# Attention pipeline rework: exponentials and weight splits run two blocks ahead, q/k rows regrouped so stack DMAs merge, and the x rounding of later images moved from GpSimd to the Scalar engine

A Trainium2 kernel in raw Bass, reviewed for correctness before it was run.

## The reference

~~~python
import numpy as np
import jax
import jax.numpy as jnp
def _softmax(x, axis=-1):
    return jax.nn.softmax(x, axis=axis)
def _gelu(x):
    return jax.nn.gelu(x, approximate=True)
def _silu(x):
    return jax.nn.silu(x)
def _sigmoid(x):
    return jax.nn.sigmoid(x)
def _layernorm(x, axis=-1, eps=1e-05):
    m = jnp.mean(x, axis=axis, keepdims=True)
    v = jnp.var(x, axis=axis, keepdims=True)
    return (x - m) / jnp.sqrt(v + eps)
def _scatter_add(tgt, idx, src, axis=0):
    return tgt.at[idx].add(src)
def _segment_sum(src, seg, n):
    return jax.ops.segment_sum(src, seg, n)
kernel_name = 'mk_conv_seq_d1_conv_nchw512_r2_c1aab3'
def setup_inputs(seed: int=0):
    np.random.seed(seed)
    _w = jnp.asarray
    def _rec_inputs():
        import jax
        import jax.numpy as jnp
        _gk = jax.random.key(seed)
        x = 7.22e-05 + 1 * jax.random.normal(jax.random.fold_in(_gk, 1), (4, 256, 32, 32), jnp.float32)
        return x
    x = _rec_inputs()
    def _L0_conv_setup():
        import jax, jax.numpy as jnp
        import numpy as np
        C = 256
        CQK = C // 8
        key = jax.random.key(seed)
        ks = jax.random.split(key, 7)
        s = 0.02
        x = jax.random.normal(ks[0], (4, C, 32, 32), dtype=jnp.float32)
        Wq = jax.random.normal(ks[1], (CQK, C), dtype=jnp.float32) * s
        bq = jnp.zeros((CQK,), dtype=jnp.float32)
        Wk = jax.random.normal(ks[2], (CQK, C), dtype=jnp.float32) * s
        bk = jnp.zeros((CQK,), dtype=jnp.float32)
        Wv = jax.random.normal(ks[3], (C, C), dtype=jnp.float32) * s
        bv = jnp.zeros((C,), dtype=jnp.float32)
        return {'x': x, 'Wq': Wq, 'bq': bq, 'Wk': Wk, 'bk': bk, 'Wv': Wv, 'bv': bv}
    _L0_conv_all = _L0_conv_setup()
    _L0_conv_in = {k: v for k, v in _L0_conv_all.items() if k in ('Wq', 'bq', 'Wk', 'bk', 'Wv', 'bv')}
    del _L0_conv_all
    return {'x': x, 'L0_conv_Wq': _L0_conv_in['Wq'], 'L0_conv_bq': _L0_conv_in['bq'], 'L0_conv_Wk': _L0_conv_in['Wk'], 'L0_conv_bk': _L0_conv_in['bk'], 'L0_conv_Wv': _L0_conv_in['Wv'], 'L0_conv_bv': _L0_conv_in['bv']}
def reference(x, L0_conv_Wq, L0_conv_bq, L0_conv_Wk, L0_conv_bk, L0_conv_Wv, L0_conv_bv):
    import jax
    import jax.numpy as jnp
    def _L0_conv_ref(x, Wq, bq, Wk, bk, Wv, bv):
        import jax, jax.numpy as jnp
        import numpy as np
        C = 256
        CQK = C // 8
        B, Cc, W, H = x.shape
        N = W * H
        xf = x.reshape(B, Cc, N)
        q = jnp.einsum('oc,bcn->bon', Wq, xf) + bq[None, :, None]
        k = jnp.einsum('oc,bcn->bon', Wk, xf) + bk[None, :, None]
        v = jnp.einsum('oc,bcn->bon', Wv, xf) + bv[None, :, None]
        scores = jnp.einsum('bqi,bqj->bij', q, k)
        attn = jax.nn.softmax(scores, axis=-1)
        out = jnp.einsum('bcj,bij->bci', v, attn)
        return out.reshape(B, Cc, W, H) + x
    def _gn(v, G=32, eps=1e-05):
        B_, C_, H_, W_ = v.shape
        g = v.reshape(B_, G, C_ // G, H_, W_)
        m = jnp.mean(g, axis=(2, 3, 4), keepdims=True)
        s = jnp.var(g, axis=(2, 3, 4), keepdims=True)
        return ((g - m) / jnp.sqrt(s + eps)).reshape(v.shape)
    def _ln_c(v, eps=1e-06):
        m = jnp.mean(v, axis=1, keepdims=True)
        s = jnp.var(v, axis=1, keepdims=True)
        return (v - m) / jnp.sqrt(s + eps)
    def _ln_t(v, eps=1e-05):
        m = jnp.mean(v, axis=-1, keepdims=True)
        s = jnp.var(v, axis=-1, keepdims=True)
        return (v - m) / jnp.sqrt(s + eps)
    def _to_tokens(v):
        B_, C_, H_, W_ = v.shape
        return v.reshape(B_, C_, H_ * W_).transpose(0, 2, 1)
    def _from_tokens(t, like):
        B_, C_, H_, W_ = like.shape
        return t.transpose(0, 2, 1).reshape(B_, C_, H_, W_)
    x = _L0_conv_ref(x, L0_conv_Wq, L0_conv_bq, L0_conv_Wk, L0_conv_bk, L0_conv_Wv, L0_conv_bv)
    return x
_drawn_inputs = setup_inputs
def setup_inputs(seed=0):
    import zlib
    import numpy as np
    out = dict(_drawn_inputs(seed))
    spreads = {'L0_conv_bq': (0.0, 0.8), 'L0_conv_bk': (0.0, 0.8), 'L0_conv_bv': (0.0, 0.1)}
    factors = {'L0_conv_Wq': 4.268, 'L0_conv_Wk': 4.042, 'L0_conv_Wv': 3.241}
    for name, (base, spread) in spreads.items():
        noise = np.random.default_rng([zlib.crc32(name.encode()), seed]).standard_normal(out[name].shape)
        drawn = base * np.exp(spread * noise) if base else spread * noise
        out[name] = jnp.asarray(drawn.astype(out[name].dtype))
    for name, factor in factors.items():
        out[name] = (out[name] * factor).astype(out[name].dtype)
    return out
~~~

## The kernel before

This version passed the check below.

~~~python
from contextlib import ExitStack
import concourse.bass as bass
from concourse import mybir
def nonlocal_attention(nc, x, wqk_t, bias_qk, wv_t, bv, out):
    fp32 = mybir.dt.float32
    fp32r = mybir.dt.float32r
    ALU = mybir.AluOpType
    ACT = mybir.ActivationFunctionType
    AX = mybir.AxisListType
    P = 128
    BATCH, C, N = x.shape
    CQK = C // 8
    CT = C // P
    HALF = N // 2
    JT = N // P
    TH = JT // 2
    PER = 2 * JT
    RING = 4
    SHIFT = 3 * CQK
    K_A = SHIFT
    K_B = SHIFT + 2
    DMA = 16
    HI, LO = 0, 1
    x_v = x.rearrange("b (t p) n -> b p t n", p=P)
    out_v = out.rearrange("b (t p) n -> b p t n", p=P)
    ctx = ExitStack()
    with ctx:
        def sb(name, shape, dt=fp32):
            return ctx.enter_context(nc.sbuf_tensor(name, shape, dt))
        def sem(name):
            return ctx.enter_context(nc.semaphore(name))
        x_sb = sb("x_sb", [P, BATCH, CT, N])
        x_hi = sb("x_hi", [P, CT, N], fp32r)
        x_lo = sb("x_lo", [P, CT, N], fp32r)
        wqk = sb("wqk", [P, CT, P])
        wqk_hi = sb("wqk_hi", [P, CT, P], fp32r)
        wqk_lo = sb("wqk_lo", [P, CT, P], fp32r)
        wv = sb("wv", [P, CT, C])
        wv_hi = sb("wv_hi", [P, CT, C], fp32r)
        wv_lo = sb("wv_lo", [P, CT, C], fp32r)
        bias = sb("bias", [P, 1])
        lo_rows = sb("lo_rows", [P, 1])
        lo_bias = sb("lo_bias", [P, 1])
        bv_sb = sb("bv_sb", [P, CT])
        eye = sb("eye", [P, P])
        eye_r = sb("eye_r", [P, P], fp32r)
        ones = sb("ones", [P, N])
        qk_cut = sb("qk_cut", [P, N], fp32r)
        qk_parts = sb("qk_parts", [P, N], fp32r)
        q_a = sb("q_a", [P, N], fp32r)
        k_a = sb("k_a", [P, N], fp32r)
        q_b = sb("q_b", [P, N], fp32r)
        k_b = sb("k_b", [P, N], fp32r)
        v_hi = sb("v_hi", [P, JT, C], fp32r)
        v_lo = sb("v_lo", [P, JT, C], fp32r)
        dump = sb("dump", [P, 2, N])
        negmax = sb("negmax", [P, JT])
        rowsum = sb("rowsum", [P, JT])
        logsum = sb("logsum", [P, JT])
        shift = sb("shift", [P, JT])
        shift_parts = sb("shift_parts", [P, JT, 2], fp32r)
        w_full = sb("w_full", [P, RING, HALF])
        w_hi = sb("w_hi", [P, RING, HALF], fp32r)
        w_lo = sb("w_lo", [P, RING, HALF], fp32r)
        o_sb = sb("o_sb", [P, 2, CT, HALF])
        acc = [ctx.enter_context(nc.psum_tensor(f"acc{c}", [P, HALF], fp32)) for c in range(CT)]
        st = [ctx.enter_context(nc.psum_tensor(f"st{i}", [P, HALF], fp32)) for i in range(2)]
        slot = [ctx.enter_context(nc.psum_tensor(f"slot{i}", [P, N], fp32)) for i in range(2)]
        x0_in = [sem("x0_in0"), sem("x0_in1")]
        x_in = sem("x_in")
        wqk_in = sem("wqk_in")
        wv_in = sem("wv_in")
        small_in = sem("small_in")
        consts = sem("consts")
        eye_made = sem("eye_made")
        wcut = sem("wcut")
        wsplit = sem("wsplit")
        x_cut = sem("x_cut")
        x_split = sem("x_split")
        qk_ready = sem("qk_ready")
        qk_cut_done = sem("qk_cut_done")
        qk_split = sem("qk_split")
        a_in = [sem("a_in0"), sem("a_in1")]
        qb_in = [sem("qb_in0"), sem("qb_in1")]
        kb_in = [sem("kb_in0"), sem("kb_in1")]
        scores_ready = sem("scores_ready")
        negmax_ready = sem("negmax_ready")
        rowsum_ready = sem("rowsum_ready")
        logsum_ready = sem("logsum_ready")
        shift_full = sem("shift_full")
        shift_cut = sem("shift_cut")
        shift_ready = sem("shift_ready")
        row_ready = sem("row_ready")
        row_put = sem("row_put")
        v_ready = sem("v_ready")
        v_cut = sem("v_cut")
        v_split = sem("v_split")
        st_ready = sem("st_ready")
        exp_done = sem("exp_done")
        w_cut = sem("w_cut")
        w_split = sem("w_split")
        av_done = sem("av_done")
        acc_read = sem("acc_read")
        out_sent = [sem("out_sent0"), sem("out_sent1")]
        sp_passed = sem("sp_passed")
        pool_passed = sem("pool_passed")
        PRE = RING
        def cols(h):
            return slice(h * HALF, (h + 1) * HALF)
        block = ctx.enter_context(nc.Block())
        @block.sync
        def _(sp):
            for h in range(2):
                sp.sem_inc(out_sent[h], 1)
            sp.dma_start(wqk[:, :, :], wqk_t.rearrange("(t p) m -> p t m", p=P)).then_inc(wqk_in, DMA)
            for h in range(2):
                sp.dma_start(x_sb[:, 0, :, cols(h)], x_v[0, :, :, cols(h)]).then_inc(x0_in[h], DMA)
            sp.dma_start(wv[:, :, :], wv_t.rearrange("(t p) m -> p t m", p=P)).then_inc(wv_in, DMA)
            def stack(dst, row, src_row, h, done):
                sp.dma_start(dst[row * CQK:(row + 1) * CQK, cols(h)].bitcast(fp32),
                             qk_parts[src_row * CQK:(src_row + 1) * CQK, cols(h)].bitcast(fp32)).then_inc(done, DMA)
            def q_stack(dst, h, done):
                for row, src in enumerate((0, 2, 0)):
                    stack(dst, row, src, h, done)
            def k_stack(dst, h, done):
                for row, src in enumerate((1, 1, 3)):
                    stack(dst, row, src, h, done)
            def wait(done, count):
                sp.wait_ge(done, count)
                sp.sem_inc(sp_passed, 1)
            def stacks_a(b, first):
                for h in range(2):
                    wait(qk_split, 2 * b + h + 1)
                    if h == 0 and not first:
                        wait(scores_ready, JT * b)
                    q_stack(q_a, h, a_in[h])
                    k_stack(k_a, h, a_in[h])
            stacks_a(0, True)
            for h in range(2):
                q_stack(q_b, h, qb_in[h])
                k_stack(k_b, h, kb_in[h])
            def send(b, h):
                wait(acc_read, 2 * (2 * b + h) + 3)
                sp.dma_start(out_v[b, :, :, cols(h)], o_sb[:, h, :, :]).then_inc(out_sent[h], DMA)
            with sp.Fori(0, BATCH - 1) as b:
                stacks_a(b + 1, False)
                wait(st_ready, PER * b + JT)
                q_stack(q_b, 0, qb_in[0])
                send(b, 0)
                wait(st_ready, PER * b + JT + TH)
                k_stack(k_b, 0, kb_in[0])
                wait(st_ready, PER * b + PER)
                k_stack(k_b, 1, kb_in[1])
                q_stack(q_b, 1, qb_in[1])
                send(b, 1)
            send(BATCH - 1, 0)
            send(BATCH - 1, 1)
            for h in range(2):
                sp.wait_ge(out_sent[h], DMA * BATCH + 1)
        @block.gpsimd
        def _(pool):
            pool.dma_start(bias[:, :], bias_qk).then_inc(small_in, DMA)
            pool.dma_start(bv_sb[:, :], bv).then_inc(small_in, DMA)
            nc.gpsimd.memset(eye[:, :], 0.0).then_inc(eye_made, 1)
            pool.wait_ge(eye_made, 1)
            nc.gpsimd.affine_select(out=eye[:, :], in_=eye[:, :], compare_op=ALU.not_equal, fill=1.0,
                                    base=0, pattern=[[-1, P]], channel_multiplier=1).then_inc(eye_made, 1)
            for b in range(1, BATCH):
                pool.dma_start(x_sb[:, b, :, :], x_v[b]).then_inc(x_in, DMA)
                pool.wait_ge(x_in, DMA * b)
            with pool.Fori(0, BATCH - 1) as b:
                for h in range(2):
                    if h == 0:
                        pool.wait_ge(v_ready, 2 * b + 2)
                        pool.sem_inc(pool_passed, 1)
                    nc.gpsimd.tensor_copy(x_hi[:, :, cols(h)], x_sb[:, b + 1, :, cols(h)]).then_inc(x_cut, 1)
                for h in range(2):
                    pool.wait_ge(x_cut, 2 * b + h + 3)
                    pool.sem_inc(pool_passed, 1)
                    nc.gpsimd.tensor_tensor(x_lo[:, :, cols(h)], x_sb[:, b + 1, :, cols(h)],
                                            x_hi[:, :, cols(h)].bitcast(fp32), ALU.subtract).then_inc(x_split, 1)
        @block.scalar
        def _(act):
            act.preload_act_table_set("natural_log_exp_and_others")
            act.wait_ge(wqk_in, DMA)
            nc.scalar.activation(wqk_hi[:, :, :], wqk[:, :, :], ACT.Copy).then_inc(wcut, 1)
            for h in range(2):
                act.wait_ge(x0_in[h], DMA)
                nc.scalar.activation(x_hi[:, :, cols(h)], x_sb[:, 0, :, cols(h)], ACT.Copy).then_inc(x_cut, 1)
            act.wait_ge(wv_in, DMA)
            nc.scalar.activation(wv_hi[:, :, :], wv[:, :, :], ACT.Copy).then_inc(wcut, 1)
            act.wait_ge(eye_made, 2)
            nc.scalar.activation(eye_r[:, :], eye[:, :], ACT.Copy).then_inc(wcut, 1)
            act.wait_ge(consts, 3)
            nc.scalar.activation(k_b[SHIFT:K_B, :], ones[SHIFT:K_B, :], ACT.Copy).then_inc(wcut, 1)
            def cut_qk(b, h, first):
                act.wait_ge(qk_ready, 2 * b + h + 1)
                if first:
                    act.wait_ge(wsplit, 3)
                nc.scalar.activation(qk_cut[:, cols(h)], slot[h][:, 0:HALF], ACT.Identity,
                                     bias=lo_bias[:, :], scale=lo_rows[:, :]).then_inc(qk_cut_done, 1)
            def sum_exp(T, t):
                act.wait_ge(negmax_ready, T + 1)
                nc.scalar.activation(dump[:, t % 2, :], slot[(t + 1) % 2 if t < TH else t % 2][:, :], ACT.Exp,
                                     bias=negmax[:, t:t + 1], accum_out=rowsum[:, t:t + 1]).then_inc(rowsum_ready, 1)
            def log_sums(b, h):
                act.wait_ge(rowsum_ready, JT * b + TH * h + TH)
                nc.scalar.activation(logsum[:, TH * h:TH * h + TH], rowsum[:, TH * h:TH * h + TH],
                                     ACT.Ln).then_inc(logsum_ready, 1)
            def put_rows(b, h):
                act.wait_ge(row_ready, 2 * b + h + 1)
                nc.scalar.activation(q_b[SHIFT:K_B, cols(h)], slot[0][0:2, 0:HALF], ACT.Copy).then_inc(row_put, 1)
            def cut_v(b, g, first):
                act.wait_ge(v_ready, 2 * b + g + 1)
                if not first:
                    act.wait_ge(av_done, PRE + PER * (b - 1) + JT + TH * g + TH)
                nc.scalar.activation(v_hi[:, TH * g:TH * g + TH, :],
                                     slot[1][:, :].rearrange("p (j c) -> p j c", c=C), ACT.Copy).then_inc(v_cut, 1)
            def exp(n, j):
                act.wait_ge(st_ready, n + 1)
                act.wait_ge(w_split, n + 1)
                nc.scalar.activation(w_full[:, j % RING, :], st[j % 2][:, :], ACT.Exp).then_inc(exp_done, 1)
            for h in range(2):
                cut_qk(0, h, True)
            for t in range(TH):
                sum_exp(t, t)
            log_sums(0, 0)
            cut_v(0, 0, True)
            put_rows(0, 0)
            cut_v(0, 1, True)
            def unit(b, h, more):
                n = PER * b + JT * h
                nh = 1 - h
                nb = b + h
                scores = more or h == 0
                for j in range(JT):
                    exp(n + j, j)
                    if j < TH and scores:
                        sum_exp(JT * nb + TH * nh + j, TH * nh + j)
                    if j == TH - 1 and scores:
                        log_sums(nb, nh)
                    if h == 0 and more and j in (TH, TH + 1):
                        cut_qk(b + 1, j - TH, False)
                    if h == 1 and more and j == TH + 1:
                        cut_v(b + 1, 0, False)
                    if j == JT - 2 and scores:
                        put_rows(nb, nh)
                    if h == 1 and more and j == JT - 1:
                        cut_v(b + 1, 1, False)
            with act.Fori(0, BATCH - 1) as b:
                unit(b, 0, True)
                unit(b, 1, True)
            unit(BATCH - 1, 0, False)
            unit(BATCH - 1, 1, False)
        @block.vector
        def _(dve):
            dve.sem_inc(w_split, PRE)
            nc.vector.memset(lo_rows[0:2 * CQK, :], 0.0).then_inc(consts, 1)
            nc.vector.memset(lo_rows[2 * CQK:4 * CQK, :], 1.0).then_inc(consts, 1)
            nc.vector.memset(ones[SHIFT:SHIFT + 32, :], 1.0).then_inc(consts, 1)
            dve.wait_ge(wcut, 1)
            nc.vector.tensor_tensor(wqk_lo[:, :, :], wqk[:, :, :], wqk_hi[:, :, :].bitcast(fp32),
                                    ALU.subtract).then_inc(wsplit, 1)
            for h in range(2):
                dve.wait_ge(x_cut, h + 1)
                nc.vector.tensor_tensor(x_lo[:, :, cols(h)], x_sb[:, 0, :, cols(h)],
                                        x_hi[:, :, cols(h)].bitcast(fp32), ALU.subtract).then_inc(x_split, 1)
            dve.wait_ge(wcut, 2)
            nc.vector.tensor_tensor(wv_lo[:, :, :], wv[:, :, :], wv_hi[:, :, :].bitcast(fp32),
                                    ALU.subtract).then_inc(wsplit, 1)
            dve.wait_ge(small_in, 2 * DMA)
            dve.wait_ge(consts, 2)
            nc.vector.tensor_tensor(lo_bias[:, :], bias[:, :], lo_rows[:, :], ALU.mult).then_inc(wsplit, 1)
            def split_qk(b, h, first):
                dve.wait_ge(qk_cut_done, 2 * b + h + 1)
                if not first:
                    dve.wait_ge(qb_in[h], 3 * DMA * b)
                    dve.wait_ge(kb_in[h], 3 * DMA * b)
                nc.vector.scalar_tensor_tensor(out=qk_parts[:, cols(h)], in0=slot[h][:, 0:HALF], scalar=bias[:, :],
                                               in1=qk_cut[:, cols(h)].bitcast(fp32), op0=ALU.add, op1=ALU.subtract).then_inc(qk_split, 1)
            def row_max(T, t):
                dve.wait_ge(scores_ready, T + 1)
                nc.vector.tensor_reduce(out=negmax[:, t:t + 1], in_=slot[(t + 1) % 2 if t < TH else t % 2][:, :],
                                        op=ALU.max, axis=AX.X, negate=True).then_inc(negmax_ready, 1)
            def shifts(b, h, step):
                part = slice(TH * h, TH * h + TH)
                if step == 0:
                    dve.wait_ge(logsum_ready, 2 * b + h + 1)
                    nc.vector.tensor_tensor(shift[:, part], negmax[:, part], logsum[:, part],
                                            ALU.subtract).then_inc(shift_full, 1)
                elif step == 1:
                    dve.wait_ge(shift_full, 2 * b + h + 1)
                    nc.vector.tensor_copy(shift_parts[:, part, HI], shift[:, part]).then_inc(shift_cut, 1)
                else:
                    dve.wait_ge(shift_cut, 2 * b + h + 1)
                    nc.vector.tensor_tensor(shift_parts[:, part, LO], shift[:, part],
                                            shift_parts[:, part, HI].bitcast(fp32), ALU.subtract).then_inc(shift_ready, 1)
            def split_v(b, g):
                dve.wait_ge(v_cut, 2 * b + g + 1)
                part = slice(TH * g, TH * g + TH)
                nc.vector.tensor_tensor(v_lo[:, part, :], slot[1][:, :].rearrange("p (j c) -> p j c", c=C),
                                        v_hi[:, part, :].bitcast(fp32), ALU.subtract).then_inc(v_split, 1)
            def cut_w(n, j):
                dve.wait_ge(exp_done, n + 1)
                dve.wait_ge(av_done, n + 1)
                nc.vector.tensor_copy(w_hi[:, j % RING, :], w_full[:, j % RING, :]).then_inc(w_cut, 1)
            def split_w(n, j):
                dve.wait_ge(w_cut, n + 1)
                nc.vector.tensor_tensor(w_lo[:, j % RING, :], w_full[:, j % RING, :],
                                        w_hi[:, j % RING, :].bitcast(fp32), ALU.subtract).then_inc(w_split, 1)
            def finish(b, h, c):
                dve.wait_ge(av_done, PRE + PER * b + JT * h + JT)
                if c == 0:
                    dve.wait_ge(out_sent[h], DMA * b + 1)
                nc.vector.scalar_tensor_tensor(out=o_sb[:, h, c, :], in0=acc[c][:, :], scalar=bv_sb[:, c:c + 1],
                                               in1=x_sb[:, b, c, cols(h)], op0=ALU.add, op1=ALU.add).then_inc(acc_read, 1)
            for h in range(2):
                split_qk(0, h, True)
            for t in range(TH):
                row_max(t, t)
            for step in range(3):
                shifts(0, 0, step)
            split_v(0, 0)
            split_v(0, 1)
            def unit(b, h, more):
                n = PER * b + JT * h
                nh = 1 - h
                nb = b + h
                scores = more or h == 0
                for j in range(JT):
                    cut_w(n + j, j)
                    if j < TH and scores:
                        row_max(JT * nb + TH * nh + j, TH * nh + j)
                    split_w(n + j, j)
                    if h == 0 and more and j in (TH, TH + 1):
                        split_qk(b + 1, j - TH, False)
                    if h == 1 and more and j == TH + 1:
                        split_v(b + 1, 0)
                    if TH <= j < TH + 3 and scores:
                        shifts(nb, nh, j - TH)
                for c in range(CT):
                    finish(b, h, c)
                if h == 1 and more:
                    split_v(b + 1, 1)
            with dve.Fori(0, BATCH - 1) as b:
                unit(b, 0, True)
                unit(b, 1, True)
            unit(BATCH - 1, 0, False)
            unit(BATCH - 1, 1, False)
        @block.tensor
        def _(pe):
            pe.sem_inc(av_done, PRE)
            pe.sem_inc(acc_read, 1)
            def group(dst, terms):
                for i, (lhs, rhs) in enumerate(terms):
                    last = nc.tensor.matmul(dst, lhs, rhs, start=(i == 0), stop=(i == len(terms) - 1))
                return last
            def project_qk(b, h, first):
                if first:
                    pe.wait_ge(wsplit, 1)
                    pe.wait_ge(x_split, h + 1)
                else:
                    pe.wait_ge(x_split, 2 * b + h + 1)
                    pe.wait_ge(rowsum_ready, JT * (b - 1) + JT - 1 + h)
                terms = [(w[:, c, :], xs[:, c, cols(h)]) for c in range(CT)
                         for w, xs in ((wqk_hi, x_hi), (wqk_lo, x_hi), (wqk_hi, x_lo))]
                group(slot[h][:, 0:HALF], terms).then_inc(qk_ready, 1)
            def scores(T, t):
                dst = slot[(t + 1) % 2 if t < TH else t % 2]
                for h in range(2):
                    last = nc.tensor.matmul(dst[:, cols(h)], q_a[0:K_A, t * P:(t + 1) * P], k_a[0:K_A, cols(h)],
                                            start=True, stop=True)
                last.then_inc(scores_ready, 1)
            def project_v(b, g):
                for jj in range(TH):
                    px = slice((TH * g + jj) * P, (TH * g + jj + 1) * P)
                    terms = [(xs[:, c, px], w[:, c, :]) for c in range(CT)
                             for xs, w in ((x_hi, wv_hi), (x_hi, wv_lo), (x_lo, wv_hi))]
                    last = group(slot[1][:, jj * C:(jj + 1) * C], terms)
                last.then_inc(v_ready, 1)
            def rows(b, h, first):
                pe.wait_ge(shift_ready, 2 * b + h + 1)
                for t in range(TH):
                    last = nc.tensor.matmul(slot[0][0:2, t * P:(t + 1) * P], shift_parts[:, TH * h + t, :], eye_r[:, :],
                                            start=True, stop=True)
                last.then_inc(row_ready, 1)
            def scores_t(b, h, j):
                if j == 0:
                    pe.wait_ge(row_put, 2 * b + h + 1)
                    pe.wait_ge(qb_in[h], 3 * DMA * (b + 1))
                    if h == 0:
                        pe.wait_ge(kb_in[0], 3 * DMA * (b + 1))
                if j == TH and h == 0:
                    pe.wait_ge(kb_in[1], 3 * DMA * (b + 1))
                nc.tensor.matmul(st[j % 2][:, :], k_b[0:K_B, j * P:(j + 1) * P], q_b[0:K_B, cols(h)],
                                 start=True, stop=True).then_inc(st_ready, 1)
            def weigh_v(b, h, j):
                n = PER * b + JT * h + j
                r = j % RING
                if h == 0 and j in (0, TH):
                    pe.wait_ge(v_split, 2 * b + 1 + j // TH)
                pe.wait_ge(w_cut, n + 1)
                for c in range(CT):
                    ch = slice(c * P, (c + 1) * P)
                    for v in (v_hi, v_lo):
                        nc.tensor.matmul(acc[c][:, :], v[:, j, ch], w_hi[:, r, :],
                                         start=(j == 0 and v is v_hi), stop=False)
                pe.wait_ge(w_split, PRE + n + 1)
                for c in range(CT):
                    ch = slice(c * P, (c + 1) * P)
                    last = nc.tensor.matmul(acc[c][:, :], v_hi[:, j, ch], w_lo[:, r, :], start=False, stop=(j == JT - 1))
                last.then_inc(av_done, 1)
            for h in range(2):
                project_qk(0, h, True)
            for h in range(2):
                pe.wait_ge(a_in[h], 6 * DMA)
            pe.wait_ge(qk_split, 2)
            for t in range(TH):
                if t >= 2:
                    pe.wait_ge(rowsum_ready, t - 1)
                scores(t, t)
            pe.wait_ge(wsplit, 2)
            pe.wait_ge(rowsum_ready, TH - 1)
            project_v(0, 0)
            pe.wait_ge(wcut, 4)
            pe.wait_ge(rowsum_ready, TH)
            rows(0, 0, True)
            pe.wait_ge(v_split, 1)
            project_v(0, 1)
            for j in range(2):
                scores_t(0, 0, j)
            def unit(b, h, more):
                n = PER * b + JT * h
                nh = 1 - h
                nb = b + h
                has_scores = more or h == 0
                for j in range(JT):
                    if j < TH and has_scores:
                        T = JT * nb + TH * nh + j
                        if j == 0 and h == 0:
                            pe.wait_ge(row_put, 2 * b + 1)
                        elif j == 1 and h == 0:
                            pe.wait_ge(v_split, 2 * b + 2)
                        elif j == 0:
                            for half in range(2):
                                pe.wait_ge(a_in[half], 6 * DMA * (b + 2))
                            pe.wait_ge(qk_split, 2 * b + 4)
                        elif j == 1:
                            pe.wait_ge(row_put, 2 * b + 2)
                        else:
                            pe.wait_ge(rowsum_ready, T - 1)
                        scores(T, TH * nh + j)
                    if h == 0 and more and j in (TH, TH + 1):
                        project_qk(b + 1, j - TH, False)
                    if h == 1 and more and j == TH:
                        pe.wait_ge(rowsum_ready, JT * (b + 1) + TH - 1)
                        project_v(b + 1, 0)
                    if j == 0:
                        pe.wait_ge(acc_read, 2 * (2 * b + h) + 1)
                    weigh_v(b, h, j)
                    if j == JT - 2 and has_scores:
                        if h == 0 and more:
                            pe.wait_ge(qk_split, 2 * b + 3)
                        else:
                            pe.wait_ge(rowsum_ready, JT * nb + TH * nh + (TH if h else TH - 1))
                        rows(nb, nh, False)
                    if h == 1 and more and j == JT - 1:
                        pe.wait_ge(v_split, 2 * b + 3)
                        project_v(b + 1, 1)
                    ahead = j + 2
                    if ahead < JT or has_scores:
                        pe.wait_ge(exp_done, n + j + 1)
                        if ahead < JT:
                            scores_t(b, h, ahead)
                        else:
                            scores_t(nb, nh, ahead - JT)
            with pe.Fori(0, BATCH - 1) as b:
                unit(b, 0, True)
                unit(b, 1, True)
            unit(BATCH - 1, 0, False)
            unit(BATCH - 1, 1, False)
_OUT = (4, 256, 32, 32)
def kernel(x, L0_conv_Wq, L0_conv_bq, L0_conv_Wk, L0_conv_bk, L0_conv_Wv, L0_conv_bv):
    import numpy as np
    import concourse.bacc as bacc
    from concourse.bass_utils import run_bass_kernel_spmd
    x, wq, bq, wk, bk, wv, bv = (np.asarray(a) for a in (
        x, L0_conv_Wq, L0_conv_bq, L0_conv_Wk, L0_conv_bk, L0_conv_Wv, L0_conv_bv))
    images, channels = x.shape[:2]
    arrays = {
        "x": np.ascontiguousarray(x.reshape(images, channels, -1)),
        "wqk_t": np.ascontiguousarray(np.concatenate([wq, wk, wq, wk], axis=0).T),
        "bias_qk": np.ascontiguousarray(np.concatenate([bq, bk, bq, bk])[:, None]),
        "wv_t": np.ascontiguousarray(wv.T),
        "bv": np.ascontiguousarray(bv.reshape(-1, 128).T),
    }
    nc = bacc.Bacc("TRN2", target_bir_lowering=False, num_devices=1)
    args = [nc.dram_tensor(n, a.shape, mybir.dt.from_np(a.dtype), kind="ExternalInput").ap() for n, a in arrays.items()]
    out = nc.dram_tensor("out", arrays["x"].shape, mybir.dt.float32, kind="ExternalOutput").ap()
    nonlocal_attention(nc, *args, out)
    r = run_bass_kernel_spmd(nc, [arrays], core_ids=[0])
    return r.results[0]["out"].reshape(x.shape)
~~~

## The change

The change deepens the software pipeline. Transposed scores, exponentials and hi/lo weight splits run `AHEAD = 2` key blocks before the value matmuls that use them. Projection rows are reordered to q_hi, q_lo, k_hi, k_lo, so each three-row stack takes two DMAs instead of three. The Scalar engine now rounds the next image into `x_hi` through `cut_x`, which leaves GpSimd only the `x_lo` subtraction. The accumulators are released one at a time through `acc_read`.

~~~diff
--- before.py
+++ after.py
@@ -15,8 +15,9 @@
     JT = N // P
     TH = JT // 2
     PER = 2 * JT
     RING = 4
+    AHEAD = 2
     SHIFT = 3 * CQK
     K_A = SHIFT
     K_B = SHIFT + 2
     DMA = 16
@@ -103,8 +104,9 @@
         acc_read = sem("acc_read")
         out_sent = [sem("out_sent0"), sem("out_sent1")]
         sp_passed = sem("sp_passed")
         pool_passed = sem("pool_passed")
+        act_passed = sem("act_passed")
         PRE = RING
         def cols(h):
             return slice(h * HALF, (h + 1) * HALF)
         block = ctx.enter_context(nc.Block())
@@ -115,17 +117,17 @@
             sp.dma_start(wqk[:, :, :], wqk_t.rearrange("(t p) m -> p t m", p=P)).then_inc(wqk_in, DMA)
             for h in range(2):
                 sp.dma_start(x_sb[:, 0, :, cols(h)], x_v[0, :, :, cols(h)]).then_inc(x0_in[h], DMA)
             sp.dma_start(wv[:, :, :], wv_t.rearrange("(t p) m -> p t m", p=P)).then_inc(wv_in, DMA)
-            def stack(dst, row, src_row, h, done):
-                sp.dma_start(dst[row * CQK:(row + 1) * CQK, cols(h)].bitcast(fp32),
-                             qk_parts[src_row * CQK:(src_row + 1) * CQK, cols(h)].bitcast(fp32)).then_inc(done, DMA)
+            def stack(dst, row, src_row, n, h, done):
+                sp.dma_start(dst[row * CQK:(row + n) * CQK, cols(h)].bitcast(fp32),
+                             qk_parts[src_row * CQK:(src_row + n) * CQK, cols(h)].bitcast(fp32)).then_inc(done, DMA)
             def q_stack(dst, h, done):
-                for row, src in enumerate((0, 2, 0)):
-                    stack(dst, row, src, h, done)
+                stack(dst, 0, 0, 2, h, done)
+                stack(dst, 2, 0, 1, h, done)
             def k_stack(dst, h, done):
-                for row, src in enumerate((1, 1, 3)):
-                    stack(dst, row, src, h, done)
+                stack(dst, 0, 2, 1, h, done)
+                stack(dst, 1, 2, 2, h, done)
             def wait(done, count):
                 sp.wait_ge(done, count)
                 sp.sem_inc(sp_passed, 1)
             def stacks_a(b, first):
@@ -139,9 +141,9 @@
             for h in range(2):
                 q_stack(q_b, h, qb_in[h])
                 k_stack(k_b, h, kb_in[h])
             def send(b, h):
-                wait(acc_read, 2 * (2 * b + h) + 3)
+                wait(acc_read, 2 * (2 * b + h) + 4)
                 sp.dma_start(out_v[b, :, :, cols(h)], o_sb[:, h, :, :]).then_inc(out_sent[h], DMA)
             with sp.Fori(0, BATCH - 1) as b:
                 stacks_a(b + 1, False)
                 wait(st_ready, PER * b + JT)
@@ -169,13 +171,8 @@
                 pool.dma_start(x_sb[:, b, :, :], x_v[b]).then_inc(x_in, DMA)
                 pool.wait_ge(x_in, DMA * b)
             with pool.Fori(0, BATCH - 1) as b:
                 for h in range(2):
-                    if h == 0:
-                        pool.wait_ge(v_ready, 2 * b + 2)
-                        pool.sem_inc(pool_passed, 1)
-                    nc.gpsimd.tensor_copy(x_hi[:, :, cols(h)], x_sb[:, b + 1, :, cols(h)]).then_inc(x_cut, 1)
-                for h in range(2):
                     pool.wait_ge(x_cut, 2 * b + h + 3)
                     pool.sem_inc(pool_passed, 1)
                     nc.gpsimd.tensor_tensor(x_lo[:, :, cols(h)], x_sb[:, b + 1, :, cols(h)],
                                             x_hi[:, :, cols(h)].bitcast(fp32), ALU.subtract).then_inc(x_split, 1)
@@ -190,9 +187,9 @@
             act.wait_ge(wv_in, DMA)
             nc.scalar.activation(wv_hi[:, :, :], wv[:, :, :], ACT.Copy).then_inc(wcut, 1)
             act.wait_ge(eye_made, 2)
             nc.scalar.activation(eye_r[:, :], eye[:, :], ACT.Copy).then_inc(wcut, 1)
-            act.wait_ge(consts, 3)
+            act.wait_ge(consts, 5)
             nc.scalar.activation(k_b[SHIFT:K_B, :], ones[SHIFT:K_B, :], ACT.Copy).then_inc(wcut, 1)
             def cut_qk(b, h, first):
                 act.wait_ge(qk_ready, 2 * b + h + 1)
                 if first:
@@ -219,32 +216,43 @@
             def exp(n, j):
                 act.wait_ge(st_ready, n + 1)
                 act.wait_ge(w_split, n + 1)
                 nc.scalar.activation(w_full[:, j % RING, :], st[j % 2][:, :], ACT.Exp).then_inc(exp_done, 1)
+            def cut_x(b, h):
+                if h == 0:
+                    act.wait_ge(v_ready, 2 * b)
+                    act.sem_inc(act_passed, 1)
+                nc.scalar.activation(x_hi[:, :, cols(h)], x_sb[:, b, :, cols(h)], ACT.Copy).then_inc(x_cut, 1)
             for h in range(2):
                 cut_qk(0, h, True)
             for t in range(TH):
                 sum_exp(t, t)
             log_sums(0, 0)
             cut_v(0, 0, True)
             put_rows(0, 0)
+            for j in range(AHEAD):
+                exp(j, j)
             cut_v(0, 1, True)
             def unit(b, h, more):
                 n = PER * b + JT * h
                 nh = 1 - h
                 nb = b + h
                 scores = more or h == 0
                 for j in range(JT):
-                    exp(n + j, j)
+                    m = j + AHEAD
+                    if m < JT or scores:
+                        exp(n + m, m % JT)
                     if j < TH and scores:
                         sum_exp(JT * nb + TH * nh + j, TH * nh + j)
+                    if h == 0 and more and j < 2:
+                        cut_x(b + 1, j)
                     if j == TH - 1 and scores:
                         log_sums(nb, nh)
                     if h == 0 and more and j in (TH, TH + 1):
                         cut_qk(b + 1, j - TH, False)
-                    if h == 1 and more and j == TH + 1:
+                    if h == 1 and more and j == TH:
                         cut_v(b + 1, 0, False)
-                    if j == JT - 2 and scores:
+                    if j == TH + 1 and scores:
                         put_rows(nb, nh)
                     if h == 1 and more and j == JT - 1:
                         cut_v(b + 1, 1, False)
             with act.Fori(0, BATCH - 1) as b:
@@ -254,10 +262,10 @@
             unit(BATCH - 1, 1, False)
         @block.vector
         def _(dve):
             dve.sem_inc(w_split, PRE)
-            nc.vector.memset(lo_rows[0:2 * CQK, :], 0.0).then_inc(consts, 1)
-            nc.vector.memset(lo_rows[2 * CQK:4 * CQK, :], 1.0).then_inc(consts, 1)
+            for row in range(4):
+                nc.vector.memset(lo_rows[row * CQK:(row + 1) * CQK, :], float(row % 2)).then_inc(consts, 1)
             nc.vector.memset(ones[SHIFT:SHIFT + 32, :], 1.0).then_inc(consts, 1)
             dve.wait_ge(wcut, 1)
             nc.vector.tensor_tensor(wqk_lo[:, :, :], wqk[:, :, :], wqk_hi[:, :, :].bitcast(fp32),
                                     ALU.subtract).then_inc(wsplit, 1)
@@ -268,15 +276,15 @@
             dve.wait_ge(wcut, 2)
             nc.vector.tensor_tensor(wv_lo[:, :, :], wv[:, :, :], wv_hi[:, :, :].bitcast(fp32),
                                     ALU.subtract).then_inc(wsplit, 1)
             dve.wait_ge(small_in, 2 * DMA)
-            dve.wait_ge(consts, 2)
+            dve.wait_ge(consts, 4)
             nc.vector.tensor_tensor(lo_bias[:, :], bias[:, :], lo_rows[:, :], ALU.mult).then_inc(wsplit, 1)
             def split_qk(b, h, first):
                 dve.wait_ge(qk_cut_done, 2 * b + h + 1)
                 if not first:
-                    dve.wait_ge(qb_in[h], 3 * DMA * b)
-                    dve.wait_ge(kb_in[h], 3 * DMA * b)
+                    dve.wait_ge(qb_in[h], 2 * DMA * b)
+                    dve.wait_ge(kb_in[h], 2 * DMA * b)
                 nc.vector.scalar_tensor_tensor(out=qk_parts[:, cols(h)], in0=slot[h][:, 0:HALF], scalar=bias[:, :],
                                                in1=qk_cut[:, cols(h)].bitcast(fp32), op0=ALU.add, op1=ALU.subtract).then_inc(qk_split, 1)
             def row_max(T, t):
                 dve.wait_ge(scores_ready, T + 1)
@@ -320,25 +328,36 @@
                 row_max(t, t)
             for step in range(3):
                 shifts(0, 0, step)
             split_v(0, 0)
+            for j in range(AHEAD):
+                cut_w(j, j)
+                split_w(j, j)
             split_v(0, 1)
             def unit(b, h, more):
                 n = PER * b + JT * h
                 nh = 1 - h
                 nb = b + h
                 scores = more or h == 0
                 for j in range(JT):
-                    cut_w(n + j, j)
+                    m = j + AHEAD
+                    ahead = m < JT or scores
+                    if j == TH and scores:
+                        shifts(nb, nh, 0)
+                    if ahead:
+                        cut_w(n + m, m % JT)
                     if j < TH and scores:
                         row_max(JT * nb + TH * nh + j, TH * nh + j)
-                    split_w(n + j, j)
+                    if j == TH and scores:
+                        shifts(nb, nh, 1)
+                    if ahead:
+                        split_w(n + m, m % JT)
+                    if j == TH and scores:
+                        shifts(nb, nh, 2)
                     if h == 0 and more and j in (TH, TH + 1):
                         split_qk(b + 1, j - TH, False)
                     if h == 1 and more and j == TH + 1:
                         split_v(b + 1, 0)
-                    if TH <= j < TH + 3 and scores:
-                        shifts(nb, nh, j - TH)
                 for c in range(CT):
                     finish(b, h, c)
                 if h == 1 and more:
                     split_v(b + 1, 1)
@@ -349,9 +368,9 @@
             unit(BATCH - 1, 1, False)
         @block.tensor
         def _(pe):
             pe.sem_inc(av_done, PRE)
-            pe.sem_inc(acc_read, 1)
+            pe.sem_inc(acc_read, 2)
             def group(dst, terms):
                 for i, (lhs, rhs) in enumerate(terms):
                     last = nc.tensor.matmul(dst, lhs, rhs, start=(i == 0), stop=(i == len(terms) - 1))
                 return last
@@ -386,13 +405,13 @@
                 last.then_inc(row_ready, 1)
             def scores_t(b, h, j):
                 if j == 0:
                     pe.wait_ge(row_put, 2 * b + h + 1)
-                    pe.wait_ge(qb_in[h], 3 * DMA * (b + 1))
+                    pe.wait_ge(qb_in[h], 2 * DMA * (b + 1))
                     if h == 0:
-                        pe.wait_ge(kb_in[0], 3 * DMA * (b + 1))
+                        pe.wait_ge(kb_in[0], 2 * DMA * (b + 1))
                 if j == TH and h == 0:
-                    pe.wait_ge(kb_in[1], 3 * DMA * (b + 1))
+                    pe.wait_ge(kb_in[1], 2 * DMA * (b + 1))
                 nc.tensor.matmul(st[j % 2][:, :], k_b[0:K_B, j * P:(j + 1) * P], q_b[0:K_B, cols(h)],
                                  start=True, stop=True).then_inc(st_ready, 1)
             def weigh_v(b, h, j):
                 n = PER * b + JT * h + j
@@ -401,8 +420,10 @@
                     pe.wait_ge(v_split, 2 * b + 1 + j // TH)
                 pe.wait_ge(w_cut, n + 1)
                 for c in range(CT):
                     ch = slice(c * P, (c + 1) * P)
+                    if j == 0:
+                        pe.wait_ge(acc_read, 2 * (2 * b + h) + c + 1)
                     for v in (v_hi, v_lo):
                         nc.tensor.matmul(acc[c][:, :], v[:, j, ch], w_hi[:, r, :],
                                          start=(j == 0 and v is v_hi), stop=False)
                 pe.wait_ge(w_split, PRE + n + 1)
@@ -412,9 +433,9 @@
                 last.then_inc(av_done, 1)
             for h in range(2):
                 project_qk(0, h, True)
             for h in range(2):
-                pe.wait_ge(a_in[h], 6 * DMA)
+                pe.wait_ge(a_in[h], 4 * DMA)
             pe.wait_ge(qk_split, 2)
             for t in range(TH):
                 if t >= 2:
                     pe.wait_ge(rowsum_ready, t - 1)
@@ -424,27 +445,31 @@
             project_v(0, 0)
             pe.wait_ge(wcut, 4)
             pe.wait_ge(rowsum_ready, TH)
             rows(0, 0, True)
+            for j in range(AHEAD):
+                scores_t(0, 0, j)
             pe.wait_ge(v_split, 1)
             project_v(0, 1)
-            for j in range(2):
-                scores_t(0, 0, j)
             def unit(b, h, more):
                 n = PER * b + JT * h
                 nh = 1 - h
                 nb = b + h
                 has_scores = more or h == 0
                 for j in range(JT):
+                    m = j + AHEAD
+                    if m < JT or has_scores:
+                        pe.wait_ge(exp_done, n + m - 1)
+                        scores_t(b if m < JT else nb, h if m < JT else nh, m % JT)
                     if j < TH and has_scores:
                         T = JT * nb + TH * nh + j
                         if j == 0 and h == 0:
                             pe.wait_ge(row_put, 2 * b + 1)
                         elif j == 1 and h == 0:
                             pe.wait_ge(v_split, 2 * b + 2)
                         elif j == 0:
                             for half in range(2):
-                                pe.wait_ge(a_in[half], 6 * DMA * (b + 2))
+                                pe.wait_ge(a_in[half], 4 * DMA * (b + 2))
                             pe.wait_ge(qk_split, 2 * b + 4)
                         elif j == 1:
                             pe.wait_ge(row_put, 2 * b + 2)
                         else:
@@ -454,27 +479,18 @@
                         project_qk(b + 1, j - TH, False)
                     if h == 1 and more and j == TH:
                         pe.wait_ge(rowsum_ready, JT * (b + 1) + TH - 1)
                         project_v(b + 1, 0)
-                    if j == 0:
-                        pe.wait_ge(acc_read, 2 * (2 * b + h) + 1)
                     weigh_v(b, h, j)
-                    if j == JT - 2 and has_scores:
+                    if j == TH + 1 and has_scores:
                         if h == 0 and more:
                             pe.wait_ge(qk_split, 2 * b + 3)
                         else:
                             pe.wait_ge(rowsum_ready, JT * nb + TH * nh + (TH if h else TH - 1))
                         rows(nb, nh, False)
                     if h == 1 and more and j == JT - 1:
                         pe.wait_ge(v_split, 2 * b + 3)
                         project_v(b + 1, 1)
-                    ahead = j + 2
-                    if ahead < JT or has_scores:
-                        pe.wait_ge(exp_done, n + j + 1)
-                        if ahead < JT:
-                            scores_t(b, h, ahead)
-                        else:
-                            scores_t(nb, nh, ahead - JT)
             with pe.Fori(0, BATCH - 1) as b:
                 unit(b, 0, True)
                 unit(b, 1, True)
             unit(BATCH - 1, 0, False)
@@ -488,10 +504,10 @@
         x, L0_conv_Wq, L0_conv_bq, L0_conv_Wk, L0_conv_bk, L0_conv_Wv, L0_conv_bv))
     images, channels = x.shape[:2]
     arrays = {
         "x": np.ascontiguousarray(x.reshape(images, channels, -1)),
-        "wqk_t": np.ascontiguousarray(np.concatenate([wq, wk, wq, wk], axis=0).T),
-        "bias_qk": np.ascontiguousarray(np.concatenate([bq, bk, bq, bk])[:, None]),
+        "wqk_t": np.ascontiguousarray(np.concatenate([wq, wq, wk, wk], axis=0).T),
+        "bias_qk": np.ascontiguousarray(np.concatenate([bq, bq, bk, bk])[:, None]),
         "wv_t": np.ascontiguousarray(wv.T),
         "bv": np.ascontiguousarray(bv.reshape(-1, 128).T),
     }
     nc = bacc.Bacc("TRN2", target_bir_lowering=False, num_devices=1)
~~~

## The check

The check is the build for the chip, then a run in the instruction-level simulator with its race detector on. The run must end, and the outputs must be finite and agree with the reference within bounds. The ways it can end:

A. it passes
B. a data race: two accesses to the same memory (SBUF, PSUM or DRAM) that nothing orders, a PSUM bank conflict among them
C. a semaphore race: a wait that different increments can meet, or an increment or clear that is not ordered with a wait and can change what the wait sees
D. deadlock or hang: instructions wait on each other for ever, whether the build finds the cycle, the simulator stops, or the run times out
E. NaN or inf turns up in an output or on the way
F. wrong values: finite, but they differ from the reference by more than the check allows
G. a read of memory that was never written or still holds another tile's data, or an access out of bounds
H. the build refuses the kernel: no space, an operand or instruction that the hardware rules do not allow, or a check of the builder such as low-precision accumulation
I. the chip stops the program with an error

## The review, before the run

Constants: JT=8, TH=4, PER=16, RING=4, BATCH=4, DMA=16.

**`x_sb` for images 1 to 3 (least trusted).** GpSimd loads them with `pool.dma_start(x_sb[:, b, :, :], x_v[b]).then_inc(x_in, DMA)`. Only GpSimd waits: `pool.wait_ge(x_in, DMA * b)`. Before, GpSimd itself made the first read of these images (`tensor_copy` into `x_hi`), so its own wait covered that read. Everything later followed through `x_cut` and `x_split`.

Now the first reader is the Scalar engine: `nc.scalar.activation(x_hi[:, :, cols(h)], x_sb[:, b, :, cols(h)], ACT.Copy)`. Its only wait is `act.wait_ge(v_ready, 2 * b)`, which protects the old `x_hi`.

Trace loop trip 0, which calls `cut_x(1, 0)`:
- It needs `v_ready >= 2`, raised by `project_v(0, 0)` and `project_v(0, 1)`.
- Those depend on `x_split` 1 and 2, which Vector raises for image 0 from `x0_in`. `x_in` is not on that path.
- The other GpSimd signals that reach Scalar or Vector, `eye_made` and `small_in`, come from work issued before the image loads.
- GpSimd's first signal after its `x_in` waits is `x_split` 3. That sits behind `pool.wait_ge(x_cut, 2 * b + h + 3)`, so it comes after `cut_x(1, 0)` itself.
- `pool_passed` has no waiter.

The DMA write of `x_sb[:, 1]` and the Scalar read of it are therefore unordered. `cut_x(1, 1)` adds no wait and has the same gap. Images 2 and 3 are covered: `v_ready >= 4` needs `x_split` from GpSimd, which follows all three `x_in` waits. In simulated time the 1 MiB load probably lands well before the read, so values would likely be right. A race detector working from semaphores should still report it.

**`x_hi` and `x_lo` reuse.** `v_ready >= 2(b+1)` covers the PE reads of the previous image. GpSimd's `x_lo` write follows `x_cut`, so it inherits that order. Safe.

**q/k regrouping.** Weights and biases are q,q,k,k and `lo_rows` is 0,1,0,1, so `qk_parts` holds q_hi, q_lo, k_hi, k_lo. The q stack is hi,lo,hi and the k stack is hi,hi,lo, the same product as before. Four DMAs per half match `4 * DMA`. Two each match `2 * DMA` on `qb_in` and `kb_in`. `consts` reaches 5, and its first four increments are the `lo_rows` memsets. Partition starts are 0, 32, 64 and 96. Safe.

**`acc_read`.** It starts at 2 and gains 2 per unit u. PE waits for 2u+c+1, which at u=1 gives 3 and 4, one per released accumulator. `send` waits for 2u+4, after both. `acc[0]` and `acc[1]` occupy separate banks. Safe.

**`st` banks.** `scores_t` at m waits for `exp_done >= n+m-1`, meaning exp m-2 has read that bank. Safe.

**Ring of four.** Exp n needs `w_split >= n+1`, the split of n-4. `cut_w` n needs `av_done >= n+1`, the matmul of n-4. Two ahead fits.

**`slot` reuse.** In h=0, `rows` at j=5 waits `qk_split >= 2b+3`, after `project_qk(b+1, 0)` used slot 0. In h=1 it waits for four row sums of image b+1. The next score write to slot 0 waits on `row_put`. `project_v(b+1, 1)` waits on `v_split`. Safe.

**`v_hi`, `q_b`, `k_b`.** The earlier `cut_v` still waits for weigh_v j=3 of the last unit. `put_rows` at j=5 follows Scalar's own `st_ready` waits on the old readers. The SP stacks wait for `st_ready` 16b+8, +12 and +16. Safe.

**Deadlock.** In the prologue, `scores_t` needs `put_rows`, which needs `rows`, and none of these needs `project_v(0, 1)`. At j=4 to 7, Scalar issues its exp before the cut that waits on PE, and PE's waits point to earlier work. The last unit skips m>=8 on all three engines. No cycle found.

**Numerics.** Unchanged formulas and matmul terms.

Chances: A 6%, B 87%, C 2%, D 2%, E 0.5%, F 0.5%, G 1%, H 0.5%, I 0.5%.

Forecast: B

## The result

The version failed with a data race.

~~~text
RaceCondition: Single-core race (core 0)
READ(x_sb) without proper synchronization with prior op WRITE(x_sb) that updates x_in to 16, but this READ only waited on x_in >= 0. The prior op is SDMA packets on SWDGE queue 0 (qPoolDynamic) engines 0,1,2,3,4,5,6,7,8,9,10,11,12,13,14,15 (#2 on engine 0).
Prior Instruction I-174 :  PL DMACopy out=[dt.float32@x_sb_set+2048:[[8192, 128], [1024, 2], [1, 1024]]] in=[dt.float32@x_set+262144:[[1024, 128], [131072, 2], [1, 1024]]] queue=qPoolDynamic mode=Copy oob_is_err=True cce_op=AluOpType.bypass single_packet=False ant_dge_precooked=False  update:S[x_in]+=16
Current Instruction I-286 : ACT Activation out=[dt.float32r@x_hi_set:[[2048, 128], [1024, 2], [1, 512]]] in=[dt.float32@x_sb_set:R[Activation_tmp_284][[8192, 128], [1024, 2], [1, 512]], 0, 1, 0] func=ActivationFunctionType.Copy  update:S[x_cut]++1
~~~

## The repair

A later version passed the same check. Against the failing version:

~~~diff
--- before.py
+++ after.py
@@ -219,6 +219,7 @@
                 nc.scalar.activation(w_full[:, j % RING, :], st[j % 2][:, :], ACT.Exp).then_inc(exp_done, 1)
             def cut_x(b, h):
                 if h == 0:
+                    act.wait_ge(x_in, DMA * b)
                     act.wait_ge(v_ready, 2 * b)
                     act.sem_inc(act_passed, 1)
                 nc.scalar.activation(x_hi[:, :, cols(h)], x_sb[:, b, :, cols(h)], ACT.Copy).then_inc(x_cut, 1)
~~~

## Why

**The fault.** The change moved the first read of images 1 to 3 from GpSimd to the Scalar engine, and the wait for their loads did not move with it. GpSimd still issues `pool.dma_start(x_sb[:, b, :, :], x_v[b]).then_inc(x_in, DMA)` and is still the only engine that waits on `x_in`, in `pool.wait_ge(x_in, DMA * b)`. In the version before, the first reader was GpSimd's own `tensor_copy` into `x_hi`, placed after those waits, so program order covered it.

The first reader is now `nc.scalar.activation(x_hi[:, :, cols(h)], x_sb[:, b, :, cols(h)], ACT.Copy)` in `cut_x`. Its only wait is `act.wait_ge(v_ready, 2 * b)`, which protects the old contents of `x_hi` from being overwritten too early. On trip 0 it says nothing about the arrival of `x_sb`.

**Reading the message.** One image holds 256 × 1024 = 262144 elements in DRAM and 2 × 1024 = 2048 elements per partition in `x_sb`. The addresses `x_set+262144` and `x_sb_set+2048` therefore name the load of image 1, which takes `x_in` from 0 to 16. The reader writes `x_hi_set` from offset 0 with a last dimension of 512, so it is the first column half. Only trip 0 of the Scalar loop rounds image 1, so the read is `cut_x(1, 0)`.

On that trip the wait is `v_ready >= 2`, raised by `project_v(0, 0)` and `project_v(0, 1)`. These rest on image 0's loads (`x0_in`), on the weights, and on `x_split` counts 1 and 2, which Vector raises. No edge on that path leads back to `x_in`.

GpSimd's `small_in` and `eye_made` signals come from work issued before the image loads. Its later signal, `x_split` 3, follows `pool.wait_ge(x_cut, 2 * b + h + 3)`, which needs the `x_cut` that `cut_x(1, 0)` itself raises. The order known to the Scalar engine is therefore `x_in >= 0`, as the message says.

Images 2 and 3 were ordered already. `cut_x(2, 0)` needs `v_ready >= 4`, which rests on `x_split` 3 and 4 from GpSimd, and GpSimd raises those only after all three loads have been waited for.

**The repair.** The single added line is `act.wait_ge(x_in, DMA * b)`. `cut_x` is called with `b + 1`, so over the three trips it waits for 16, 32 and 48. GpSimd waits for each load before it issues the next, so only one load is in flight on `x_in` at a time. A count of 16 × b therefore means that image b has landed in full, and no other load's increments can meet the wait. The second half, `cut_x(b + 1, 1)`, follows on the same engine and is covered by the same wait.

This is a real cure, because it creates the missing edge from the load to its reader. It does not merely quiet the checker. The waits for 32 and 48 add no order that was missing. The lines around it, `act.wait_ge(v_ready, 2 * b)` and `act.sem_inc(act_passed, 1)`, were in the failing version too and have no part in the cure. The rest of the change (the two-block lead, the merged stacks, the `acc_read` counts) stayed as it was and passed the check.

**Not settled.** The run stopped at the race, so nothing shows whether the load would in fact have landed before the read, or whether the values would have been wrong.

## On a chip

It could do harm: the Scalar engine might round bytes of image 1 that have not arrived, and the wrong `x_hi` would go into q, k and v for that image without an error. GpSimd forms `x_lo` after the load, as the image minus that `x_hi`, so finite stale bytes would be made up in part, at a loss of precision. This rests on the code and on the Trainium skill's "DMA: Bandwidth & Descriptors", which says that only the full completion count shows that the data has landed. Nothing shown says whether a chip's timing would let the read come first.

## The review in hindsight

The review was right, down to the buffer, the image and the instruction. The deciding step was to ask which wait orders the new first reader with the load, and then to trace `v_ready >= 2` back to its sources and find "`x_in` is not on that path." It also closed the way round through GpSimd by noting that `x_split` 3 comes after the `x_cut` of the same call, and it separated trip 0 from the later trips, where `v_ready >= 4` does carry the order.

Its remark that the load "probably lands well before the read" is a guess about timing that no run shows. It rightly did not let that guess decide the letter.

## What to carry to other kernels

When a read moves from one engine to another, list every wait the old engine had passed before it, including waits outside the loop, and check that the new engine has each one that the read needs or inherits it through a semaphore. A wait that guards the destination against early overwriting need not say anything about whether the source has arrived. Trace the first trip by itself: later trips can inherit an order that the first does not have.
